# A change to a kernel

A Trainium2 kernel in raw Bass. Each change is traced through the code before it is run; then its result is given, and at the end why.

## The inputs

From the reference program:

~~~python
kernel_name = 'mk_sandwich_d1_jaxref_r4_909d2b'
~~~

The reference program's inputs, by name, type and shape:

~~~text
L0_attn_x: float32 [8, 512, 256]
L0_attn_Wqkv: float32 [768, 256]
L0_attn_bqkv: float32 [768]
L0_attn_Wout: float32 [256, 256]
L0_attn_bout: float32 [256]
L0_attn_Wimp: float32 [1, 256]
L0_attn_bimp: float32 [1]
L0_attn_Walpha: float32 [16, 256]
L0_attn_balpha: float32 [16]
L0_attn_spike_threshold: float32 []
L0_attn_log_k: float32 [16]
L0_attn_qk_scale: float32 []
L0_ffn_Wr: float32 [8, 256]
L0_ffn_W1: float32 [8, 256, 1024]
L0_ffn_b1: float32 [8, 1024]
L0_ffn_Wo: float32 [1024, 256]
L0_ffn_bo: float32 [256]
L0_ffn_gamma: float32 [256]
L0_ffn_beta: float32 [256]
~~~

## The kernel

This version passes the check below. Parts that the changes do not touch are left out, as marked.

~~~python
import numpy as np
import concourse.bass as bass
from concourse import mybir
from contextlib import ExitStack
F32 = mybir.dt.float32
BF16 = mybir.dt.bfloat16
I32 = mybir.dt.int32
U32 = mybir.dt.uint32
ALU = mybir.AluOpType
ACT = mybir.ActivationFunctionType
AXX = mybir.AxisListType.X
P = 128
B, T, C = 8, 512, 256
H, D = 16, 16
E, FF = 8, 1024
NT = T // P
CC = C // P
FC = FF // P
TOK = B * T
TILES = TOK // P
HG = 4
G = H // HG
QKV = 3 * C
# ... lines 24 to 37 stand in the diff
FB = -2.952890362403119
FC0 = 17.482113414249277
FSCALE = 0.42046220252761046
YMIN = float(np.log1p(0.5e-6))
SINH = [1.0 / 6, 1.0 / 120, 1.0 / 5040, 1.0 / 362880, 1.0 / 39916800, 1.0 / 6227020800]
def inverse_sqrt(nc, link, out, v, t):
    link(nc.vector.tensor_scalar(t.bitcast(I32), v.bitcast(I32), 1, None, ALU.logical_shift_right))
    link(nc.vector.tensor_scalar(out.bitcast(I32), t.bitcast(I32), -1.0, float(0x5F3759DF), ALU.mult, ALU.add))
    for _ in range(3):
        link(nc.vector.scalar_tensor_tensor(out=t, in0=v, scalar=-0.5, in1=out, op0=ALU.mult, op1=ALU.mult))
        link(nc.vector.tensor_tensor(t, t, out, ALU.mult))
        link(nc.vector.scalar_tensor_tensor(out=out, in0=t, scalar=1.5, in1=out, op0=ALU.add, op1=ALU.mult))
def units_of_group():
    out = []
    for h in (0, 2):
        for k in (h, h + 1):
            out.append([(k, 0, 0, P), (k, 2, P, 3 * P)])
            out.append([(k, 3, 0, 4 * P)])
        out.append([(h, 1, 0, 2 * P), (h + 1, 1, 2 * P, 2 * P)])
    return out
UNITS = [(g, u) for g in range(G) for u in units_of_group()]
UG = len(UNITS) // G
NU = len(UNITS)
def sandwich_kernel(nc, x, w_all, b_all, wout_t, bout, thr, log_k, qk_scale, wr_t, w1, b1, wo, bo, gamma, beta, out):
    ctx = ExitStack()
    with ctx:
        def sb(name, shape, dt=F32):
# ... lines 65 to 71 stand in the diff
            cleared.append(s.num)
            return s
        def clear_all():
            assert cleared == list(range(cleared[0], cleared[0] + len(cleared)))
            nc.all_engine_barrier(sems_to_clear=range(cleared[0], cleared[-1] + 1))
        def bc(ap, shape):
            return ap.broadcast_to(shape)
        PSH = ctx.enter_context(nc.psum_tensor("banks", [P, 8 * 512], F32))
        bank = [PSH[:, 512 * i:512 * (i + 1)] for i in range(8)]
        MB, EB, PTB = (0, 1), (2, 3), (4, 5)
        BA, BB = 6, 7
        ident = sb("ident", [P, P])
        ident_bf = sb("ident_bf", [P, P], BF16)
        mask_bf = sb("mask_bf", [P, P], BF16)
        ones = sb("ones", [P, P])
        lower = sb("lower", [P, P])
        wall = sb("wall", [P, CC, COLS])
        ball = sb("ball", [P, COLS])
        woutT = sb("woutT", [P, CC, C])
        boutB = sb("boutB", [P, C])
        wrT = sb("wrT", [P, CC, E])
# ... lines 93 to 98 left out
        iota_i = sb("iota_i", [P, 64], I32)
        iota_e = sb("iota_e", [P, E])
        iota_k = sb("iota_k", [P, BLOCKS])
        iota_cap = sb("iota_cap", [P, E])
        iota_p = sb("iota_p", [P, 1])
        pid_i = sb("pid_i", [P, 1], I32)
        cap_i = sb("cap_i", [P, E], I32)
        fill = sb("fill", [P, ROW])
        base = sb("base", [P, E])
        idcol = sb("idcol", [P, NT], I32)
        xs_d = nc.dram_tensor("xs_scratch", ((E * CAPB + 1) * P, ROW), F32, kind="Internal").ap()
# ... lines 110 to 154 left out
        s_hTc = sem("hT_copied")
        s_lg = sem("router_logits_ready")
        s_oh = sem("onehot_ready")
        s_rank = sem("ranks_ready")
        s_pos = sem("slots_ready")
        s_id = sem("numbers_ready")
        s_hb = sem("expert_h_biased")
        s_ehT = sem("expert_h_transposed")
        s_ehTc = sem("expert_hT_copied")
        s_up = sem("expert_up_ready")
        s_gelu = sem("gelu_ready")
        s_down = sem("expert_down_ready")
        s_sum = sem("down_read")
        s_n1 = sem("first_norm_ready")
# ... lines 169 to 175 stand in the diff
            @block.sync
            def _(sp):
                for c in range(CC):
                    sp.dma_start(wall[:, c, :], w_all[c * P:(c + 1) * P, :]).then_inc(s_w, 16)
                    sp.dma_start(woutT[:, c, :], wout_t[c * P:(c + 1) * P, :]).then_inc(s_w, 16)
                    sp.dma_start(wrT[:, c, :], wr_t[c * P:(c + 1) * P, :]).then_inc(s_w, 16)
                sp.dma_start(ball[:, :], b_all.partition_broadcast(P)).then_inc(s_w, 16)
                sp.dma_start(boutB[:, :], bout.partition_broadcast(P)).then_inc(s_w, 16)
                sp.dma_start(thrB[:, :], thr.partition_broadcast(P)).then_inc(s_w, 16)
                sp.dma_start(logk[:, :], log_k.partition_broadcast(P)).then_inc(s_w, 16)
                sp.dma_start(qks[:, :], qk_scale.partition_broadcast(P)).then_inc(s_w, 16)
                sp.wait_ge(s_fillset, 1)
                sp.dma_start(xs_d[E * CAPB * P:(E * CAPB + 1) * P, :], fill[:, :]).then_inc(s_fill, 16)
                sp.wait_ge(s_w, NW)
                sp.wait_ge(s_fill, 16)
            @block.gpsimd
            def _(pool):
# ... lines 193 to 197 left out
                nc.gpsimd.memset(fill[:, 0:2 * C], 0.0)
                nc.gpsimd.memset(fill[:, 2 * C:ROW].bitcast(I32), TOK).then_inc(s_fillset, 1)
                nc.gpsimd.memset(ones[:, :], 1.0)
                nc.gpsimd.memset(ident[:, :], 0.0)
                nc.gpsimd.memset(ident_bf[:, :], 0.0)
                link(nc.gpsimd.memset(mask_bf[:, :], 0.0))
                nc.gpsimd.affine_select(out=ident[:, :], in_=ident[:, :], compare_op=ALU.not_equal, fill=1.0,
# ... lines 205 to 213 left out
                nc.gpsimd.iota(cap_i[:, :], pattern=[[CAPB * P, E]], base=0, channel_multiplier=0)
                link(nc.gpsimd.iota(iota_i[:, 0:BLOCKS], pattern=[[1, BLOCKS]], base=0, channel_multiplier=0))
                nc.gpsimd.tensor_copy(iota_k[:, :], iota_i[:, 0:BLOCKS])
                nc.gpsimd.tensor_copy(iota_e[:, :], iota_i[:, 0:E])
# ... lines 218 to 230 left out
            def _(dve):
# ... lines 232 to 240 left out
                link(nc.vector.tensor_scalar(safe[:, :], safe[:, :], 1.0, None, ALU.add))
# ... lines 242 to 244 left out
                link(nc.vector.scalar_tensor_tensor(out=lk2[:, :], in0=logk[:, :], scalar=0.0, in1=gcoef[:, :],
                                                    op0=ALU.max, op1=ALU.add))
                link(nc.vector.tensor_scalar(lk2[:, :], lk2[:, :], 1e-6, None, ALU.add))
# ... lines 248 to 251 left out
        def ab(name, shape, dt=F32):
            return actx.enter_context(nc.sbuf_tensor(name, shape, dt))
        x_sb = ab("x_sb", [P, NT, C])
        xnT = ab("xnT", [P, CC, T])
        xnT2 = ab("xnT2", [P, CC, T])
# ... lines 257 to 287 left out
        ytok = ab("ytok", [P, NT, C])
        ob = ab("ob", [P, NT, C])
        xrow = ab("xrow", [P, NT, ROW])
        lgs = ab("lgs", [P, NT, E])
# ... lines 292 to 294 left out
        onehot = ab("onehot", [P, NT, E])
        run = ab("run", [P, NT, E])
        posf = ab("posf", [P, NT])
        pos = ab("pos", [P, NT], I32)
# ... lines 299 to 313 left out
        def batch_of(b):
            one = x_v[b:b + 1] if isinstance(b, int) else x_v[bass.ds(b, 1)]
# ... lines 316 to 327 left out
        def turn(b, units, head, tail):
            preps = (list(range(1, G)) if units else []) + ([G] if head else [])
            prev = tail
            def now(k, lag):
                return units if k >= lag else prev
            def done(u, lag):
                if u < 0 and not prev:
                    return 0
                return max(u + lag + 1, 0) if prev else u + 1
            def finished(g):
                return g + 1 + (1 if prev else 0)
# ... lines 339 to 341 left out
            with nc.Block() as block:
                @block.sync
                def _(sp):
                    if head:
                        sp.dma_start(x_sb[:, :, :], batch_of(b + 1)).then_inc(s_x, 16)
                    if tail:
                        sp.dma_start(xrow[:, :, 0:C], batch_of(b - 1)).then_inc(s_xr, 16)
                @block.vector
                def _(dve):
# ... lines 351 to 362 left out
                    def row_scale(eps):
                        link(nc.vector.tensor_scalar(vare[:, :], mv[:, :, 1], eps, None, ALU.add))
                        inverse_sqrt(nc, link, rstd[:, :], vare[:, :], rtmp[:, :])
                    def normalise(dst_of, rows_of, signal):
                        for j in range(NT):
                            last = nc.vector.tensor_scalar(dst_of(j), rows_of(j), mv[:, j, 0:1], rstd[:, j:j + 1],
                                                           ALU.subtract, ALU.mult)
                        last.then_inc(signal, 1)
                    def distance(u):
                        if done(u, T_LAG) > 0:
                            dve.wait_ge(s_t, done(u, T_LAG))
                        nc.vector.scalar_tensor_tensor(out=cR[u % RC][:, :], in0=yR[u % RY][:, :], scalar=YMIN,
                                                       in1=cR[u % RC][:, :], op0=ALU.max, op1=ALU.mult).then_inc(s_f, 1)
                    def scores(u):
                        dve.wait_ge(s_f, done(u, F_LAG))
                        if done(u, E_LAG) > 0:
                            dve.wait_ge(s_e, done(u, E_LAG))
                        for i, (h, t, off, w) in enumerate(unit_of(u)[1]):
                            last = nc.vector.tensor_tensor_reduce(
                                out=cR[u % RC][:, off:off + w], in0=cR[u % RC][:, off:off + w],
                                in1=bank[EB[u % 2]][:, off:off + w], scale=-1.0, scalar=3e38, op0=ALU.add,
                                op1=ALU.min, accum_out=nm[:, u % RC, i:i + 1])
                        last.then_inc(s_comb, 1)
                    def keep_probsT(u):
                        g, unit = unit_of(u)
                        if done(u, X_LAG) > 0:
                            dve.wait_ge(s_pt, done(u, X_LAG))
                        if u >= UG and u % UG == 0 and finished(g - 2) > 0:
                            dve.wait_ge(s_pv, finished(g - 2))
                        src = bank[PTB[u % 2]]
# ... lines 393 to 396 left out
                        else:
                            for h, t, off, w in unit:
                                at = t * (t + 1) // 2
                                last = nc.vector.tensor_copy(PT[g % 2][:, h, at:at + t + 1, :],
                                                             src[:, off:off + w].rearrange("p (j q) -> p j q", q=P))
                        last.then_inc(s_ptc, 1)
                    def heads(g):
                        dve.wait_ge(s_ovT, finished(g))
                        if g == 0 and tail:
                            dve.wait_ge(s_yT, CC)
                        v = bank[BA].rearrange("p (t h d) -> p t h d", t=NT, h=HG)
# ... lines 408 to 415 left out
                    x1_of = lambda j: xrow[:, j, 0:C]
                    h_of = lambda j: xrow[:, j, C:2 * C]
                    def tail_bias():
                        dve.wait_ge(s_o, NT)
                        nc.vector.tensor_tensor(ob[:, :, :], PSH[:, 512 * BA:512 * (BA + 2)].rearrange(
                            "p (t c) -> p t c", t=NT), bc(boutB[:, :].unsqueeze(1), [P, NT, C]),
                            ALU.add).then_inc(s_or, 1)
# ... lines 423 to 425 left out
                    def tail_norm():
                        row_scale(1e-5)
                        normalise(ob_of, ob_of, s_on)
# ... lines 429 to 432 left out
                    def tail_h():
                        normalise(h_of, x1_of, s_h)
# ... lines 435 to 469 left out
                    def head_bias(j):
# ... lines 471 to 474 left out
                        nc.vector.tensor_tensor(qkv[:, j, :], PSH[:, 512 * BA:512 * BA + COLS], ball[:, :],
                                                ALU.add).then_inc(s_qkv, 1)
# ... lines 477 to 564 left out
                def _(act):
                    def copy_operands_qe(g):
                        i, at = g % 2, preps.index(g)
                        if units and done(UG * (g - 1) - 1, E_LAG) > 0:
                            act.wait_ge(s_e, done(UG * (g - 1) - 1, E_LAG))
                        act.wait_ge(s_tokT, 3 * at + 1)
                        for h in range(HG):
                            rows = slice(2 * D * h, 2 * D * (h + 1))
                            last = nc.scalar.copy(Qz[i][rows, h, :], bank[BA][rows, :])
                        last.then_inc(s_evac, 1)
                        act.wait_ge(s_tokT, 3 * at + 2)
                        nc.scalar.copy(KE[i][:, :], bank[BB]).then_inc(s_evac, 1)
                    def copy_operands_m(g):
                        act.wait_ge(s_tokT, 3 * preps.index(g) + 3)
                        nc.scalar.copy(KM[g % 2][:, :], bank[BA]).then_inc(s_evac, 1)
                    def log(u):
                        act.wait_ge(s_m, done(u, 0))
                        if done(u - RY, F_LAG) > 0:
                            act.wait_ge(s_f, done(u - RY, F_LAG))
                        nc.scalar.activation(yR[u % RY][:, :], bank[MB[u % 2]], ACT.Ln, bias=0.5,
                                             scale=0.5).then_inc(s_ln, 1)
                    def square1(u):
                        act.wait_ge(s_ln, done(u, 0))
                        if done(u - RC, X_LAG) > 0:
                            act.wait_ge(s_pt, done(u - RC, X_LAG))
                        nc.scalar.activation(cR[u % RC][:, :], yR[u % RY][:, :], ACT.Square, bias=FA).then_inc(s_a, 1)
                    def square2(u):
                        if done(u, 0) > 0:
                            act.wait_ge(s_a, done(u, 0))
                        nc.scalar.activation(cR[u % RC][:, :], cR[u % RC][:, :], ACT.Square, bias=FB,
                                             scale=FS).then_inc(s_b, 1)
                    def probs(u):
                        if done(u, S_LAG) > 0:
                            act.wait_ge(s_comb, done(u, S_LAG))
# ... lines 599 to 602 left out
                    def copy_pv(g):
# ... lines 604 to 606 left out
                        nc.scalar.copy(ov[:, :], bank[BB]).then_inc(s_ov, 1)
                    def copy_transposed(dst, ready, done_):
                        for c in range(CC):
                            act.wait_ge(ready, c + 1)
                            nc.scalar.copy(dst[:, c, :], bank[BA + c]).then_inc(done_, 1)
                    for k in range(NU):
# ... lines 613 to 628 left out
                        if head and k == 26:
# ... lines 630 to 632 left out
                            nc.scalar.activation(sqb[:, :, :, :].rearrange("p t n d -> p t (n d)"),
                                                 qkv[:, :, 0:2 * C], ACT.Square).then_inc(s_sq, 1)
# ... lines 635 to 641 left out
                def _(pool):
                    def part(col, g):
                        at = col + g % G * HG * D
# ... lines 645 to 647 left out
                    def build_q(g):
# ... lines 649 to 652 left out
                        if preps.index(g) >= 2:
                            pool.wait_ge(s_tokT, 3 * preps.index(g) - 3)
# ... lines 655 to 666 left out
                    def build_v(g):
# ... lines 668 to 671 left out
                        nc.gpsimd.tensor_copy(vaug[g % G][:, :, :, 0:D], part(2 * C, g)).then_inc(s_v, 1)
                    def difference(u):
                        if done(u, W_LAG) > 0:
                            pool.wait_ge(s_b, done(u, W_LAG))
                        nc.gpsimd.tensor_tensor(cR[u % RC][:, :], yR[u % RY][:, :], cR[u % RC][:, :],
                                                ALU.subtract).then_inc(s_d, 1)
                    def factor(u):
                        g, unit = unit_of(u)
                        if done(u, D_LAG) > 0:
                            pool.wait_ge(s_d, done(u, D_LAG))
# ... lines 682 to 686 left out
                    for k in range(NU):
                        if units and k == T_LAG:
# ... lines 689 to 691 left out
                            nc.gpsimd.tensor_scalar(gaF[:, :, :], ga_next[:, :, :], FC0, 0.0, ALU.mult,
                                                    ALU.add).then_inc(s_ga, 1)
# ... lines 694 to 696 left out
                        if now(k, D_LAG):
                            difference(k - D_LAG)
                        if tail and k == 3:
                            nc.gpsimd.tensor_copy(xrow[:, :, 2 * C].bitcast(I32), idcol[:, :]).then_inc(s_id, 1)
                        if tail and k == 17:
                            pool.wait_ge(s_on, 1)
                            pool.wait_ge(s_xr, 16)
                            nc.gpsimd.tensor_tensor(xrow[:, :, 0:C], xrow[:, :, 0:C], ob[:, :, :],
                                                    ALU.add).then_inc(s_x1, 1)
                        if tail and k == 36:
# ... lines 707 to 709 left out
                            for j in range(NT):
                                pool.indirect_dma_start(
                                    out=xs_d, out_offset=bass.IndirectOffsetOnAxis(ap=pos[:, j:j + 1], axis=0),
                                    in_=xrow[:, j, :], in_offset=None).then_inc(s_sent, 16)
                        for first, build in ((0, build_q), (1, build_k), (2, build_v)):
                            g = BUILD_AT.get(k - first)
# ... lines 716 to 720 left out
                def _(pe):
                    def transpose_into(dst, src):
                        for j in range(NT):
                            last = nc.tensor.transpose(bank[dst][:, j * P:(j + 1) * P],
                                                       src[:, j, :, :].rearrange("p h d -> p (h d)"), ident[:, :])
                        last.then_inc(s_tokT, 1)
                    def transpose_operands_qe(g):
                        at = preps.index(g)
                        pe.wait_ge(s_tok, 6 * (at + 1))
                        if at >= 1:
                            pe.wait_ge(s_evac, 3 * at)
                        if g == 1 and head:
                            pe.wait_ge(s_xnT, CC)
# ... lines 734 to 737 left out
                        if g >= 3 and units:
# ... lines 739 to 743 left out
                    def transpose_operands_m(g):
                        pe.wait_ge(s_evac, 3 * preps.index(g) + 1)
                        transpose_into(BA, tokM[g % 2])
                    def lorentz(u):
# ... lines 748 to 750 left out
                        if done(u - 2, 0) > 0:
                            pe.wait_ge(s_ln, done(u - 2, 0))
                        for h, t, off, w in unit:
                            last = nc.tensor.matmul(bank[MB[u % 2]][:, off:off + w],
# ... lines 755 to 757 left out
                    def dots(u):
                        g, unit = unit_of(u)
                        if done(u - 2, S_LAG) > 0:
                            pe.wait_ge(s_comb, done(u - 2, S_LAG))
                        for h, t, off, w in unit:
                            dst = bank[EB[u % 2]]
# ... lines 764 to 768 left out
                    def transpose_probs(u):
                        if done(u, P_LAG) > 0:
                            pe.wait_ge(s_p, done(u, P_LAG))
                        if done(u - 2, K_LAG) > 0:
                            pe.wait_ge(s_ptc, done(u - 2, K_LAG))
                        for j in range(4):
                            last = nc.tensor.transpose(bank[PTB[u % 2]][:, j * P:(j + 1) * P],
                                                       cR[u % RC][:, j * P:(j + 1) * P], ident[:, :])
                        last.then_inc(s_pt, 1)
                    def values(g):
                        if g >= 1:
                            pe.wait_ge(s_v, g)
                        if done(UG * (g + 1) - 1, K_LAG) > 0:
                            pe.wait_ge(s_ptc, done(UG * (g + 1) - 1, K_LAG))
                        if units:
                            pe.wait_ge(s_evac, 3 * (g + 1) + 2 if g + 2 in preps else 3 * len(preps))
                        for t in range(NT):
                            for j in range(t + 1):
                                for h in range(HG):
                                    last = nc.tensor.matmul(bank[BB][2 * D * h:2 * D * (h + 1), t * P:(t + 1) * P],
# ... lines 789 to 793 left out
                    def transpose_values(g):
                        pe.wait_ge(s_ov, finished(g))
                        if units:
# ... lines 797 to 799 left out
                        for j in range(NT):
                            last = nc.tensor.transpose(bank[BA][:, j * P:(j + 1) * P], ov[:, j * P:(j + 1) * P],
                                                       ident[:, :])
                        last.then_inc(s_ovT, 1)
                    def transpose_rows(rows_of, signal):
                        for c in range(CC):
                            for j in range(NT):
                                last = nc.tensor.transpose(bank[BA + c][:, j * P:(j + 1) * P],
                                                           rows_of(j)[:, c * P:(c + 1) * P], ident[:, :])
                            last.then_inc(signal, 1)
                    def project_out():
                        pe.wait_ge(s_yTc, CC)
                        for j in range(NT):
                            for c in range(CC):
                                last = nc.tensor.matmul(bank[BA + j // 2][:, (j % 2) * C:(j % 2 + 1) * C],
                                                        xnT2[:, c, j * P:(j + 1) * P], woutT[:, c, :],
                                                        start=(c == 0), stop=(c == CC - 1))
                            last.then_inc(s_o, 1)
                    def route():
                        pe.wait_ge(s_hTc, CC)
                        for j in range(NT):
                            for c in range(CC):
                                last = nc.tensor.matmul(bank[BA][:, j * E:(j + 1) * E], xnT2[:, c, j * P:(j + 1) * P],
                                                        wrT[:, c, :], start=(c == 0), stop=(c == CC - 1))
                        last.then_inc(s_lg, 1)
                    def rank():
                        pe.wait_ge(s_oh, 1)
                        oh = onehot[:, :, :].rearrange("p i e -> p (i e)")
                        nc.tensor.matmul(bank[BA][:, 64:64 + NT * E], lower[:, :], oh, start=True, stop=True)
                        nc.tensor.matmul(bank[BA][:, 128:128 + NT * E], ones[:, :], oh, start=True,
                                         stop=True).then_inc(s_rank, 1)
                    def project(j):
                        pe.wait_ge(s_xnT, CC)
                        if j == 0 and units:
# ... lines 834 to 836 left out
                        for dst, c0, c1 in ((BA, 0, 512), (BB, 512, COLS)):
                            for c in range(CC):
                                last = nc.tensor.matmul(bank[dst][:, 0:c1 - c0], xnT[:, c, j * P:(j + 1) * P],
                                                        wall[:, c, c0:c1], start=(c == 0), stop=(c == CC - 1))
                        last.then_inc(s_proj, 1)
                    for k in range(NU):
                        if units:
                            lorentz(k)
                        if now(k, E_LAG):
                            dots(k - E_LAG)
                        if now(k, X_LAG):
# ... lines 848 to 852 left out
                        if prev and k == 7:
                            values(-1)
                        if prev and k == 9:
                            transpose_values(-1)
                        if units and k in (17, 27, 37):
                            values(k // UG - 1)
                        if units and k in (19, 29, 39):
# ... lines 860 to 870 left out
                        if tail and k == 31:
                            pe.wait_ge(s_h, 1)
                            if units:
# ... lines 874 to 876 left out
                            transpose_rows(lambda j: xrow[:, j, C:2 * C], s_hT)
# ... lines 878 to 882 left out
        turn(-1, units=False, head=True, tail=False)
        turn(0, units=True, head=True, tail=False)
        with nc.Fori(1, B - 1) as b:
            turn(b, units=True, head=True, tail=True)
        turn(B - 1, units=True, head=False, tail=True)
        turn(B, units=False, head=False, tail=True)
        actx.close()
        woS = sb("woS", [P, FC, C])
        boB = sb("boB", [P, C])
        gaB = sb("gaB", [P, C])
        beB = sb("beB", [P, C])
        block_row = sb("block_row", [P, BLOCKS], I32)
        block_expert = sb("block_expert", [P, BLOCKS], I32)
        cnt = sb("cnt", [P, E])
        cnt_i = sb("cnt_i", [P, E], I32)
        nblk = sb("nblk", [P, E])
        ends = [sb(f"ends{i}", [P, E]) for i in range(2)]
        cmp = sb("cmp", [P, BLOCKS, E])
        ebf = sb("ebf", [P, BLOCKS])
        stf = sb("stf", [P, BLOCKS])
        pad_f = sb("pad_f", [P, E])
        pad_i = sb("pad_i", [P, E], I32)
        with nc.Block() as block:
            @block.sync
            def _(sp):
                sp.dma_start(woS[:, :, :], wo.rearrange("(f p) c -> p f c", p=P)).then_inc(s_w, 16)
                for dst, src in ((boB, bo), (gaB, gamma), (beB, beta)):
                    sp.dma_start(dst[:, :], src.partition_broadcast(P)).then_inc(s_w, 16)
                sp.wait_ge(s_w, 64)
            @block.vector
            def _(dve):
# ... lines 914 to 918 left out
                link(nc.vector.tensor_scalar(pad_f[:, :], base[:, :], iota_p[:, 0:1], None, ALU.add))
                nc.vector.tensor_copy(pad_i[:, :], pad_f[:, :]).then_inc(s_pos, 1)
                link(nc.vector.scalar_tensor_tensor(out=cnt[:, :], in0=base[:, :], scalar=float(P - 1),
                                                    in1=iota_cap[:, :], op0=ALU.add, op1=ALU.subtract))
# ... lines 923 to 927 left out
                while s < E:
                    nc.vector.tensor_copy(ends[z][:, 0:s], ends[a][:, 0:s])
                    link(nc.vector.tensor_tensor(ends[z][:, s:E], ends[a][:, s:E], ends[a][:, 0:E - s], ALU.add))
                    a, z, s = z, a, 2 * s
                link(nc.vector.tensor_tensor(cmp[:, :, :], bc(ends[a][:, :].unsqueeze(1), [P, BLOCKS, E]),
                                             bc(iota_k[:, :].unsqueeze(2), [P, BLOCKS, E]), ALU.is_le))
                link(nc.vector.reduce_sum(ebf[:, :], cmp[:, :, :], AXX))
                link(nc.vector.tensor_tensor(cmp[:, :, :], cmp[:, :, :],
                                             bc(nblk[:, :].unsqueeze(1), [P, BLOCKS, E]), ALU.mult))
                link(nc.vector.reduce_sum(stf[:, :], cmp[:, :, :], AXX))
                link(nc.vector.tensor_tensor(stf[:, :], iota_k[:, :], stf[:, :], ALU.subtract))
                link(nc.vector.scalar_tensor_tensor(out=stf[:, :], in0=ebf[:, :], scalar=float(E), in1=stf[:, :],
                                                    op0=ALU.is_lt, op1=ALU.mult))
                link(nc.vector.scalar_tensor_tensor(out=stf[:, :], in0=ebf[:, :], scalar=float(CAPB), in1=stf[:, :],
                                                    op0=ALU.mult, op1=ALU.add))
                nc.vector.tensor_copy(block_row[:, :], stf[:, :])
                link(nc.vector.tensor_scalar(ebf[:, :], ebf[:, :], float(E - 1), None, ALU.min))
                link(nc.vector.tensor_copy(block_expert[:, :], ebf[:, :]))
            @block.gpsimd
            def _(pool):
                pool.wait_ge(s_pos, 1)
                for e in range(E):
                    pool.indirect_dma_start(out=xs_d, out_offset=bass.IndirectOffsetOnAxis(ap=pad_i[:, e:e + 1], axis=0),
                                            in_=fill[:, :], in_offset=None).then_inc(s_pad, 16)
                pool.wait_ge(s_pad, 16 * E)
        clear_all()
        w1_v = w1.rearrange("e (c p) f -> e p c f", p=P)
# ... lines 955 to 963 stand in the diff
        hid = [sb(f"hid{i}", [P, FC, P]) for i in range(2)]
        acc = [sb(f"acc{i}", [P, BG, C]) for i in range(2)]
        res = [sb(f"res{i}", [P, BG, C]) for i in range(2)]
        ids = [sb(f"ids{i}", [P, BG], I32) for i in range(2)]
        e6 = sb("e6", [P, BG, 6])
        emv = sb("emv", [P, BG, 2])
# ... lines 970 to 997 stand in the diff
                    def link(ins):
                        n[0] += 1
                        ins.then_inc(s_dve, 1)
                        dve.wait_ge(s_dve, n[0])
                    def normalise(a, eps, signal):
                        for j in range(BG):
                            last = nc.vector.bn_stats(e6[:, j, :], a[:, j, :])
                        link(last)
                        for j in range(BG):
                            last = nc.vector.bn_aggr(emv[:, j, :], e6[:, j, :])
                        link(last)
                        link(nc.vector.tensor_scalar(eva[:, :], emv[:, :, 1], eps, None, ALU.add))
                        inverse_sqrt(nc, link, ers[:, :], eva[:, :], etm[:, :])
                        for j in range(BG):
# ... lines 1012 to 1105 stand in the diff
                    def link(ins):
# ... lines 1107 to 1151 stand in the diff
    from concourse import mybir as _mybir
    from concourse.bass_utils import run_bass_kernel_spmd as _run
    a = {k: _np.asarray(v) for k, v in inputs.items()}
    tr = lambda m: _np.ascontiguousarray(_np.swapaxes(m, -1, -2))
    laid = [
        ("x", a["L0_attn_x"]),
        ("w_all", _np.ascontiguousarray(_np.concatenate(
            [tr(a["L0_attn_Wqkv"]), tr(a["L0_attn_Walpha"]), tr(a["L0_attn_Wimp"])], axis=1))),
        ("b_all", _np.concatenate([a["L0_attn_bqkv"], a["L0_attn_balpha"], a["L0_attn_bimp"]])),
        ("wout_t", tr(a["L0_attn_Wout"])),
        ("bout", a["L0_attn_bout"]),
        ("thr", a["L0_attn_spike_threshold"].reshape(1)),
        ("log_k", a["L0_attn_log_k"]),
        ("qk_scale", a["L0_attn_qk_scale"].reshape(1)),
# ... lines 1166 to 1179 left out
    args.append(nc.dram_tensor("out_x", (B, T, C), F32, kind="ExternalOutput").ap())
# ... lines 1181 to 1183 left out
~~~

## The check

Each version is built for the chip and then run in the instruction-level simulator with its race detector on. The run must end, and the outputs must be finite and agree with the reference within bounds. A version can fail by a data race, a semaphore race, a deadlock, NaN or inf, wrong values, a read of memory that it has not written, or a refusal by the build. The simulator fills memory that was never written with NaN and refuses most reads of bytes that still belong to an earlier tile.

## Change 1, to the kernel above

~~~diff
--- before.py
+++ after.py
@@ -24,14 +24,13 @@
 COLS = QKV + H + 1
 NQK = 2 * H
 SLOTS = TOK // P + E - 1
-BG = 4
-PER_ITER = 20
-ITERS = -(-SLOTS // PER_ITER)
-BLOCKS = ITERS * PER_ITER
+BG = 5
+NB = 2 * BG
+TURNS = -(-SLOTS // NB)
+BLOCKS = TURNS * NB
 CAPB = TOK // P + 1
 ROW = 2 * C + 1
-RR = 2 * BG
-RW = 3
+RW = BG
 MASKED = -1e30
 FA = 2.5069359320797613
 FS = 0.02068334648608328
@@ -65,7 +64,7 @@
             return ctx.enter_context(nc.sbuf_tensor(name, shape, dt))
         s_sent = ctx.enter_context(nc.semaphore("rows_sent"))
         s_pad = ctx.enter_context(nc.semaphore("empty_rows_sent"))
-        s_out = [ctx.enter_context(nc.semaphore(f"rows_out_{i}")) for i in range(2)]
+        s_out = ctx.enter_context(nc.semaphore("rows_out"))
         cleared = []
         def sem(name):
             s = ctx.enter_context(nc.semaphore(name))
@@ -169,7 +168,7 @@
         s_gb = sem("gamma_beta_ready")
         s_n2 = sem("second_norm_ready")
         s_res = sem("expert_rows_ready")
-        s_rows = [sem(f"rows_loaded_{i}") for i in range(RR)]
+        s_rows = [sem(f"rows_loaded_{i}") for i in range(NB)]
         s_w1 = [sem(f"expert_loaded_{i}") for i in range(RW)]
         NW = 16 * (3 * CC + 5)
         with nc.Block() as block:
@@ -955,9 +954,8 @@
         b1_v = b1.rearrange("e (f p) -> e p f", p=P)
         xs_v = xs_d.rearrange("(k p) c -> k p c", p=P)
         out_v = out.rearrange("b t c -> (b t) c")
-        NG = PER_ITER // BG
-        rows = [sb(f"rows{i}", [P, ROW]) for i in range(RR)]
-        hb = [sb(f"hb{i}", [P, C]) for i in range(RR)]
+        rows = [sb(f"rows{i}", [P, ROW]) for i in range(NB)]
+        hb = [sb(f"hb{i}", [P, C]) for i in range(RW)]
         w1S = [sb(f"w1S{i}", [P, CC, FF]) for i in range(RW)]
         b1S = [sb(f"b1S{i}", [P, FC]) for i in range(RW)]
         hnT = [sb(f"hnT{i}", [P, CC, P]) for i in range(2)]
@@ -970,28 +968,53 @@
         ers = sb("ers", [P, BG])
         eva = sb("eva", [P, BG])
         etm = sb("etm", [P, BG])
-        with nc.Fori(0, ITERS) as it:
+        ROWS_LAG = 2
+        UP_LAG = 3
+        DOWN_LAG = 4
+        NORM_AT = (BG - 1 + DOWN_LAG, NB - 1 + DOWN_LAG)
+        def expert_turn(it, units, prev):
+            def now(k, lag):
+                return units if k >= lag else prev
+            def done(u, lag):
+                if u < 0 and not prev:
+                    return 0
+                return max(u + lag + 1, 0) if prev else u + 1
+            def group_at(k, after):
+                for g in range(2):
+                    at = NORM_AT[g] + after
+                    if at == k and units or at == k + NB and prev:
+                        return g
+                return None
+            def groups_done(g, after):
+                at = NORM_AT[g] + after
+                if at < NB:
+                    return 1 if units else 0
+                first = [x for x in range(2) if NORM_AT[x] + after >= NB]
+                return first.index(g) + 1 if prev else 0
             with nc.Block() as block:
                 @block.sync
                 def _(sp):
-                    for k in range(PER_ITER):
-                        i = k % RR
-                        if k >= RR:
-                            sp.wait_ge(s_res, (k - RR) // BG + 1)
-                            sp.wait_ge(s_ehT, k - RR + 1)
-                        at = sp.value_load(block_row[0:1, bass.ds(it * PER_ITER + k, 1)], min_val=0, max_val=E * CAPB)
-                        sp.dma_start(rows[i][:, :], xs_v[bass.ds(at, 1)].rearrange("o p c -> p (o c)")
-                                     ).then_inc(s_rows[i], 16)
+                    for k in range(NB if units else 0):
+                        if prev:
+                            sp.wait_ge(s_res, k // BG + 1)
+                        at = sp.value_load(block_row[0:1, bass.ds(it * NB + k, 1)], min_val=0, max_val=E * CAPB)
+                        sp.dma_start(rows[k][:, :], xs_v[bass.ds(at, 1)].rearrange("o p c -> p (o c)")
+                                     ).then_inc(s_rows[k], 16)
                         i = k % RW
-                        if k >= RW:
-                            sp.wait_ge(s_up, k - RW + 1)
-                            sp.wait_ge(s_gelu, 2 * (k - RW + 1))
-                        e = sp.value_load(block_expert[0:1, bass.ds(it * PER_ITER + k, 1)], min_val=0, max_val=E - 1)
+                        if done(k - RW, UP_LAG) > 0:
+                            sp.wait_ge(s_up, done(k - RW, UP_LAG))
+                            sp.wait_ge(s_gelu, 2 * done(k - RW, UP_LAG))
+                        e = sp.value_load(block_expert[0:1, bass.ds(it * NB + k, 1)], min_val=0, max_val=E - 1)
                         sp.dma_start(w1S[i][:, :, :], w1_v[bass.ds(e, 1)].rearrange("o p c f -> p (o c) f")
                                      ).then_inc(s_w1[i], 16)
                         with nc.allow_non_contiguous_dma("an expert's bias, a column per chunk"):
                             sp.dma_start(b1S[i][:, :], b1_v[bass.ds(e, 1)].rearrange("o p f -> p (o f)")
                                          ).then_inc(s_w1[i], 16)
+                    if units:
+                        for k in range(NB):
+                            sp.wait_ge(s_rows[k], 16)
+                        for i in range(RW):
+                            sp.wait_ge(s_w1[i], 32 * (NB // RW))
                 @block.vector
                 def _(dve):
                     n = [0]
@@ -1012,94 +1035,98 @@
                             last = nc.vector.tensor_scalar(a[:, j, :], a[:, j, :], emv[:, j, 0:1], ers[:, j:j + 1],
                                                            ALU.subtract, ALU.mult)
                         last.then_inc(signal, 1)
-                    def add_down(k):
-                        g, j = k // BG, k % BG
-                        dve.wait_ge(s_down, k + 1)
-                        dve.wait_ge(s_hb, k + 1)
-                        if j == 0 and g >= 2:
-                            dve.wait_ge(s_res, g - 1)
-                        nc.vector.tensor_tensor(acc[g % 2][:, j, :], bank[4 + k % 2][:, 0:C], hb[k % RR][:, :],
+                    def add_down(u):
+                        g, j = u % NB // BG, u % BG
+                        dve.wait_ge(s_down, done(u, DOWN_LAG))
+                        if done(u, ROWS_LAG) > 0:
+                            dve.wait_ge(s_hb, done(u, ROWS_LAG))
+                        if u >= 0 and j == 0 and prev:
+                            dve.wait_ge(s_res, g + 1)
+                        nc.vector.tensor_tensor(acc[g][:, j, :], bank[4 + u % 2][:, 0:C], hb[u % RW][:, :],
                                                 ALU.add).then_inc(s_sum, 1)
                     def first_norm(g):
-                        dve.wait_ge(s_sum, BG * (g + 1))
-                        normalise(acc[g % 2], 1e-12, s_n1)
+                        u = (g + 1) * BG - 1
+                        dve.wait_ge(s_sum, done(u if NORM_AT[g] < NB else u - NB, DOWN_LAG))
+                        normalise(acc[g], 1e-12, s_n1)
                     def second_norm(g):
-                        dve.wait_ge(s_gb, g + 1)
-                        normalise(acc[g % 2], 1e-5, s_n2)
-                    for k in range(PER_ITER):
-                        add_down(k)
-                        if k % BG == 1 and k > BG:
-                            second_norm(k // BG - 1)
-                        if k % BG == BG - 1:
-                            first_norm(k // BG)
-                    second_norm(NG - 1)
+                        if groups_done(g, 1) > 0:
+                            dve.wait_ge(s_gb, groups_done(g, 1))
+                        normalise(acc[g], 1e-5, s_n2)
+                    for k in range(NB):
+                        if now(k, DOWN_LAG):
+                            add_down(k - DOWN_LAG)
+                        if group_at(k, 0) is not None:
+                            first_norm(group_at(k, 0))
+                        if group_at(k, 2) is not None:
+                            second_norm(group_at(k, 2))
                 @block.scalar
                 def _(act):
-                    def copy_hT(k):
-                        act.wait_ge(s_ehT, k + 1)
-                        if k >= 2:
-                            act.wait_ge(s_up, k - 1)
-                        nc.scalar.copy(hnT[k % 2][:, :, :],
-                                       bank[6 + k % 2][:, 0:CC * P].rearrange("p (c q) -> p c q", c=CC)
+                    def copy_hT(u):
+                        act.wait_ge(s_ehT, done(u, ROWS_LAG))
+                        if done(u - 2, UP_LAG) > 0:
+                            act.wait_ge(s_up, done(u - 2, UP_LAG))
+                        nc.scalar.copy(hnT[u % 2][:, :, :],
+                                       bank[6 + u % 2][:, 0:CC * P].rearrange("p (c q) -> p c q", c=CC)
                                        ).then_inc(s_ehTc, 1)
-                    def gelu(k):
-                        i = k % RW
-                        act.wait_ge(s_w1[i], 32 * (k // RW + 1))
-                        if k >= 2:
-                            act.wait_ge(s_down, k - 1)
+                    def gelu(u):
+                        i = u % RW
+                        act.wait_ge(s_up, done(u, UP_LAG))
+                        if u >= 0:
+                            act.wait_ge(s_w1[i], 32 * (u // RW + 1))
+                        if done(u - 2, DOWN_LAG) > 0:
+                            act.wait_ge(s_down, done(u - 2, DOWN_LAG))
                         for half in range(2):
-                            act.wait_ge(s_up, k + 1)
                             for f in range(half * FC // 2, (half + 1) * FC // 2):
-                                at = 1024 * (k % 2) + P * f
-                                last = nc.scalar.activation(hid[k % 2][:, f, :], PSH[:, at:at + P], ACT.Gelu,
+                                at = 1024 * (u % 2) + P * f
+                                last = nc.scalar.activation(hid[u % 2][:, f, :], PSH[:, at:at + P], ACT.Gelu,
                                                             bias=b1S[i][:, f:f + 1])
                             last.then_inc(s_gelu, 1)
-                    copy_hT(0)
-                    for k in range(PER_ITER):
-                        if k + 1 < PER_ITER:
-                            copy_hT(k + 1)
-                        gelu(k)
+                    for k in range(NB):
+                        if now(k, ROWS_LAG):
+                            copy_hT(k - ROWS_LAG)
+                        if now(k, UP_LAG):
+                            gelu(k - UP_LAG)
                 @block.tensor
                 def _(pe):
-                    def turn_rows(k):
-                        i = k % RR
-                        pe.wait_ge(s_rows[i], 16 * (k // RR + 1))
-                        if k >= 2:
-                            pe.wait_ge(s_ehTc, k - 1)
+                    def turn_rows(u):
+                        if u >= 0:
+                            pe.wait_ge(s_rows[u], 16)
+                        if done(u - 2, ROWS_LAG) > 0:
+                            pe.wait_ge(s_ehTc, done(u - 2, ROWS_LAG))
                         for c in range(CC):
-                            last = nc.tensor.transpose(bank[6 + k % 2][:, c * P:(c + 1) * P],
-                                                       rows[i][:, C + c * P:C + (c + 1) * P], ident[:, :])
+                            last = nc.tensor.transpose(bank[6 + u % 2][:, c * P:(c + 1) * P],
+                                                       rows[u % NB][:, C + c * P:C + (c + 1) * P], ident[:, :])
                         last.then_inc(s_ehT, 1)
-                    def up(k):
-                        i = k % RW
-                        pe.wait_ge(s_ehTc, k + 1)
-                        pe.wait_ge(s_w1[i], 32 * (k // RW + 1))
-                        if k >= 2:
-                            pe.wait_ge(s_gelu, 2 * (k - 1))
+                    def up(u):
+                        i = u % RW
+                        if done(u, ROWS_LAG) > 0:
+                            pe.wait_ge(s_ehTc, done(u, ROWS_LAG))
+                        if u >= 0:
+                            pe.wait_ge(s_w1[i], 32 * (u // RW + 1))
+                        if done(u - 2, UP_LAG) > 0:
+                            pe.wait_ge(s_gelu, 2 * done(u - 2, UP_LAG))
                         for f in range(FC):
-                            at = 1024 * (k % 2) + P * f
+                            at = 1024 * (u % 2) + P * f
                             for c in range(CC):
                                 last = nc.tensor.matmul(PSH[:, at:at + P], w1S[i][:, c, f * P:(f + 1) * P],
-                                                        hnT[k % 2][:, c, :], start=(c == 0), stop=(c == CC - 1))
+                                                        hnT[u % 2][:, c, :], start=(c == 0), stop=(c == CC - 1))
                         last.then_inc(s_up, 1)
-                    def down(k):
-                        if k >= 2:
-                            pe.wait_ge(s_sum, k - 1)
+                    def down(u):
+                        if done(u - 2, DOWN_LAG) > 0:
+                            pe.wait_ge(s_sum, done(u - 2, DOWN_LAG))
+                        if done(u, UP_LAG) > 0:
+                            pe.wait_ge(s_gelu, 2 * done(u, UP_LAG))
                         for f in range(FC):
-                            if f % (FC // 2) == 0:
-                                pe.wait_ge(s_gelu, 2 * k + 1 + f // (FC // 2))
-                            last = nc.tensor.matmul(bank[4 + k % 2][:, 0:C], hid[k % 2][:, f, :], woS[:, f, :],
+                            last = nc.tensor.matmul(bank[4 + u % 2][:, 0:C], hid[u % 2][:, f, :], woS[:, f, :],
                                                     start=(f == 0), stop=(f == FC - 1))
                         last.then_inc(s_down, 1)
-                    turn_rows(0)
-                    turn_rows(1)
-                    up(0)
-                    for k in range(PER_ITER):
-                        if k + 2 < PER_ITER:
-                            turn_rows(k + 2)
-                        if k + 1 < PER_ITER:
-                            up(k + 1)
-                        down(k)
+                    for k in range(NB):
+                        if now(k, UP_LAG):
+                            up(k - UP_LAG)
+                        if now(k, ROWS_LAG):
+                            turn_rows(k - ROWS_LAG)
+                        if now(k, DOWN_LAG):
+                            down(k - DOWN_LAG)
                 @block.gpsimd
                 def _(pool):
                     n = [0]
@@ -1107,45 +1134,49 @@
                         n[0] += 1
                         ins.then_inc(s_pool, 1)
                         pool.wait_ge(s_pool, n[0])
-                    def add_bias(k):
-                        pool.wait_ge(s_rows[k % RR], 16 * (k // RR + 1))
-                        if k >= RR:
-                            pool.wait_ge(s_sum, k - RR + 1)
-                        nc.gpsimd.tensor_tensor(hb[k % RR][:, :], rows[k % RR][:, C:2 * C], boB[:, :],
+                    def add_bias(u):
+                        if u >= 0:
+                            pool.wait_ge(s_rows[u], 16)
+                        if done(u - RW, DOWN_LAG) > 0:
+                            pool.wait_ge(s_sum, done(u - RW, DOWN_LAG))
+                        nc.gpsimd.tensor_tensor(hb[u % RW][:, :], rows[u % NB][:, C:2 * C], boB[:, :],
                                                 ALU.add).then_inc(s_hb, 1)
                     def gamma_beta(g):
-                        a = acc[g % 2][:, :, :]
-                        pool.wait_ge(s_n1, g + 1)
+                        a = acc[g][:, :, :]
+                        if groups_done(g, 0) > 0:
+                            pool.wait_ge(s_n1, groups_done(g, 0))
                         link(nc.gpsimd.tensor_tensor(a, a, bc(gaB[:, :].unsqueeze(1), [P, BG, C]), ALU.mult))
                         nc.gpsimd.tensor_tensor(a, a, bc(beB[:, :].unsqueeze(1), [P, BG, C]), ALU.add).then_inc(s_gb, 1)
                     def send(g):
-                        pool.wait_ge(s_n2, g + 1)
-                        if g >= 2:
-                            pool.wait_ge(s_out[g % 2], it * (16 * BG * ((NG + 1 - g % 2) // 2)) + 16 * BG * (g // 2))
+                        if groups_done(g, 2) > 0:
+                            pool.wait_ge(s_n2, groups_done(g, 2))
                         for j in range(BG):
-                            r = rows[(g * BG + j) % RR]
-                            nc.gpsimd.tensor_tensor(res[g % 2][:, j, :], acc[g % 2][:, j, :], r[:, 0:C], ALU.add)
+                            r = rows[g * BG + j]
+                            nc.gpsimd.tensor_tensor(res[g][:, j, :], acc[g][:, j, :], r[:, 0:C], ALU.add)
                         for j in range(BG):
-                            r = rows[(g * BG + j) % RR]
-                            last = nc.gpsimd.tensor_copy(ids[g % 2][:, j:j + 1], r[:, 2 * C:ROW].bitcast(I32))
+                            r = rows[g * BG + j]
+                            last = nc.gpsimd.tensor_copy(ids[g][:, j:j + 1], r[:, 2 * C:ROW].bitcast(I32))
                         last.then_inc(s_res, 1)
-                        pool.wait_ge(s_res, g + 1)
+                        pool.wait_ge(s_res, groups_done(g, 3))
                         for j in range(BG):
                             pool.indirect_dma_start(
-                                out=out_v, out_offset=bass.IndirectOffsetOnAxis(ap=ids[g % 2][:, j:j + 1], axis=0),
-                                in_=res[g % 2][:, j, :], in_offset=None, bounds_check=TOK - 1,
-                                oob_is_err=False).then_inc(s_out[g % 2], 16)
-                    for k in range(min(RR, PER_ITER)):
-                        add_bias(k)
-                    for g in range(NG):
-                        gamma_beta(g)
-                        send(g)
-                        for k in range(RR + g * BG, min(RR + (g + 1) * BG, PER_ITER)):
-                            add_bias(k)
-                    for i in range(2):
-                        share = (NG + 1 - i) // 2
-                        pool.wait_ge(s_out[i], it * (16 * BG * share) + 16 * BG * share)
+                                out=out_v, out_offset=bass.IndirectOffsetOnAxis(ap=ids[g][:, j:j + 1], axis=0),
+                                in_=res[g][:, j, :], in_offset=None, bounds_check=TOK - 1,
+                                oob_is_err=False).then_inc(s_out, 16)
+                    for k in range(NB):
+                        if group_at(k, 3) is not None:
+                            send(group_at(k, 3))
+                        if now(k, ROWS_LAG):
+                            add_bias(k - ROWS_LAG)
+                        if group_at(k, 1) is not None:
+                            gamma_beta(group_at(k, 1))
+                    if prev:
+                        pool.wait_ge(s_out, it * (16 * NB))
             clear_all()
+        expert_turn(0, units=True, prev=False)
+        with nc.Fori(1, TURNS) as it:
+            expert_turn(it, units=True, prev=True)
+        expert_turn(TURNS, units=False, prev=True)
 def kernel(**inputs):
     import numpy as _np
     import concourse.bacc as _bacc
~~~

### Trace

1. Hunks in order.
 - Constants: `BG` 4→5, `NB` = 10, `SLOTS` = 32+7 = 39, `TURNS` = 4, `BLOCKS` = 40 (was 2·20 = 40), `RW` 3→5, `RR` gone.
 - `s_out` becomes one semaphore, outside `cleared`.
 - `s_rows` has 10 entries and `s_w1` 5.
 - Buffers: `rows` 8→10, `hb` 8→5, `w1S`/`b1S` 3→5, and `acc`/`res`/`ids` gain a fifth column.
 - The loop becomes `expert_turn(0)`, a `Fori(1, 4)` and `expert_turn(4)`, with lags: rows 2, up 3, down 4, norms at k = 8 and 13.
 - sp, dve, act, pe and pool are rewritten around `done`, `group_at` and `groups_done`.

2. Space. `w1S` is 2·1024·4 = 8192 bytes a slot, so two more add 16384. `rows` adds 2·2052 and `hb` drops 3·1024. `acc` and `res` add 4·1024. Net growth is about 21.5 KB.
 Printed expert-phase sizes: w1S 40960, rows 20520, hb 5120, hnT 2·1024, hid 2·4096, acc 10240, res 10240, woS 8192; about 105 KB. Persistent: wall 2·785·4 = 6280, ball 3140, woutT 2048, fill 2052 and small tiles, about 20 KB. `actx.close()` released the attention buffers first. About 125 KB is under the 208 KiB which the Trainium skill's SBUF page gives as usable.

3. Semaphore clearing. `cleared` must be contiguous, and `s_rows`, `s_w1` are made with `sem` last. `s_out` is made before `cleared = []`, beside `s_sent` and `s_pad`, so it is not reset and accumulates. Growth is 16·10 per turn.

4. Turn bookkeeping with `prev`. Every turn starts from zero, and `done(u, lag)` for prev is u+lag+1. At loop position k an engine handles u = k−lag, so the count after it is k+1. For `prev=False` the count is u+1. With `units=False`, work runs only for k < lag and the count is again k+1. These agree.

5. Turn 0 on pe. k=2: `turn_rows(0)` waits `s_rows[0]` ≥ 16. k=3: `up(0)` waits `s_ehTc` ≥ 1, `s_w1[0]` ≥ 32, then `turn_rows(1)`. k=4: `up(1)`, `turn_rows(2)` with `s_ehTc` ≥ done(0)=1, `down(0)` with `s_gelu` ≥ 2. act at k=2 does `copy_hT(0)`, at k=3 `copy_hT(1)` then `gelu(0)`. `copy_hT(1)` needs `s_ehT` 2, from `turn_rows(1)`, which follows `up(0)` on pe; no cycle. `up(1)` needs `s_ehTc` 2. The last position k=9 does up(6), turn_rows(7), down(5). Rows 8, 9 remain for the next turn, as do up 7–9 and down 6–9.

6. Steady turn on pe. k=0: `up(-3)`: done(-3,2)=0, so no wait; hnT for u=-3 was copied in the earlier turn, since u+10=7 and `copy_hT(7)` ran at k=9. `s_gelu` for u−2=-5: done = -1 → 0, no wait; ended by the barrier. `turn_rows(-2)`: `rows[8]`, loaded and waited by sp's `wait_ge(s_rows[k], 16)` before the Block and clear. `down(-4)`: gelu(6) ran in the earlier turn. k=1: `up(-2)` waits `s_ehTc` ≥ 1, hnT[0] from `copy_hT(-2)`. `down(-3)` waits `s_gelu` ≥ 2·done(-3,3)=2. Parities u%2 agree because 10 is even; u%5 agrees because 10 is a multiple of 5.

7. Does sp overwrite live tiles in a steady turn? `rows[k]`, k<5, waits `s_res` ≥ 1, and k≥5 waits `s_res` ≥ 2. Which sends occur in the turn: `send` at NORM_AT+3 = 11 and 16, so k=1 for group 0 and k=6 for group 1, both in the next turn. The first `s_res` is group 0, the second group 1. Rows 8, 9 are read by `turn_rows(-2)`, `turn_rows(-1)` at k=0, 1 and by `add_bias(-2)`, `add_bias(-1)`; rows 8, 9 belong to group 1. Send(1) waits second norm, which needs down of 9, whose up needs that transposition, and `add_down` waits `s_hb`. Closed transitively. For rows 0–4, turn_rows and add_bias were all in the earlier turn.

8. Weights. `w1S[k%5]` at k=0 replaces u=-5: done(-5,3) = max(-1,0) = 0, no wait; u=-5 is slot 5, whose up ran at k=8 of the earlier turn. k=1 replaces u=-4, slot 6, up at k=9: done 0. k=2 replaces -3: waits `s_up` ≥ 1 and `s_gelu` ≥ 2. k=7 replaces u=2: done = 6, up(2) at k=5, the sixth. Right. Ends: slots 5–9 are loaded before the turn ends, `32*(NB//RW)` = 64 per slot.
 A semaphore race on `s_w1[i]`: load k and load k+5 share it, and DMA increments arrive per engine. `wait 32` for u<5 while load u+5 is in flight? Load k+5 waits `s_up` ≥ done(k), and up(k) itself waited 32. Two DMAs share the first 32, but all 32 are needed. Closed.

9. sp deadlock question: in the steady turn sp at k=0 waits `s_res` ≥ 1. pool's `send(0)` at k=1 follows add_bias(-2) at k=0, which waits `s_sum` for u−5=-7: done(-7,4) = -2 → 0. Then `send(0)` waits `s_n2` ≥ groups_done(0,2): at = 10 ≥ NB; first = [0,1], gives 1. dve reaches second_norm(0) at k=0, where group_at(0,2): 10 == 0+10. It waits `s_gb`: groups_done(0,1): at=9 <NB, returns 1 if units. 

10. That value is the matter to follow. `clear_all()` zeroes `s_gb` at each turn's end, and `second_norm(0)` runs at dve k=0 of a `prev` turn (10 == 0+10). Its `gamma_beta(0)` is at 8+1 = 9, hence in the earlier turn; its increment has been cleared. The right count at that point would be 0, but `return 1 if units else 0` gives 1 in turn 1, so dve executes `wait_ge(s_gb, 1)`.

11. Who can raise `s_gb` in turn 1? pool calls `gamma_beta(1)` at k=4 (14 == 4+10) and `gamma_beta(0)` at k=9.
 - `gamma_beta(1)` stands behind pool's k=1 `send(0)`, which waits `s_n2` ≥ 1. `s_n2` is first raised by `second_norm(0)`, the very call held on dve.
 - Besides that, `gamma_beta(1)` waits `s_n1` ≥ 1 from `first_norm(1)` at dve k=3, after the held call.
 Thus dve waits for pool and pool for dve. sp also stays at `wait_ge(s_res, 1)`. The cycle does not depend on timing.

12. Is turn 1 reached? Turn 0 on dve: `add_down(0)` at k=4 to `add_down(5)` at k=9, `first_norm(0)` at k=8 with `s_sum` ≥ done(4) = 5, which five add_downs supply. pool at k=7 `add_bias(5)` waits `s_sum` ≥ 1; at k=9 `gamma_beta(0)` waits `s_n1` ≥ 1, true after `first_norm(0)`. sp's loads 5–9 wait `s_up` up to 5, and up(4) is at pe k=7. `gelu(6)` waits `s_down` ≥ 5, and down(4) is at pe k=8. act k=9 runs `copy_hT(7)` then `gelu(6)`; both are fed. Turn 0 ends.
 Its PSUM use is separate: up in banks 0–3, down in 4–5, transposes in 6–7, each reuse held by `s_gelu`, `s_sum` or `s_ehTc`. `acc[0]` is read by pool only after `s_n1`. No race appears there.

13. A further count. In a steady turn `gamma_beta(0)` at k=9 waits `s_n1` ≥ groups_done(0,0) = 1, though `first_norm(1)` at k=3 already supplies 1 and `first_norm(0)` at k=8 is the second. That would let pool touch `acc[0]` early, a possible race. It lies at k=9 of turn 1, beyond the held wait, so it is not met.

14. Remaining: `pool.wait_ge(s_out, it*(16*NB))` at turn `it` expects 160·it, and sends by then total 10·it DMAs of 16; consistent. The last turn has `units=False`, where `groups_done(0,1)` is 0.

15. Weighing: the certain fault is the wait for `s_gb` at the head of turn 1, met on every schedule before the early `s_n1` wait could matter. The forecast is that turn 0 completes, then dve and pool hold each other for ever.

Verdict before the run: it deadlocks (chance of passing: 3 in 100).

### Result

The version deadlocked.

~~~text
DeadlockException: Deadlock detected!
simulate(): machine quiescent with 27 timeline(s) still parked — deadlock:
  core 0 I-8279: parked on SemWait { wait: SyncWait { sync_type: semaphore, id: 162, ant_name: Some("gamma_beta_ready"), wait_mode: sem_ge_imm, wait_value: Some(1), wait_reg: None }, receive_overhead_ns: 7 }
  core 0 I-8501: parked on SemWait { wait: SyncWait { sync_type: semaphore, id: 155, ant_name: Some("expert_h_transposed"), wait_mode: sem_ge_imm, wait_value: Some(3), wait_reg: None }, receive_overhead_ns: 4 }
  core 0 I-8686: parked on SemWait { wait: SyncWait { sync_type: semaphore, id: 165, ant_name: Some("rows_loaded_0"), wait_mode: sem_ge_imm, wait_value: Some(16), wait_reg: None }, receive_overhead_ns: 12 }
[cut]
~~~

## Trying a fix

Steps 10 and 11 found this fault: `gamma_beta_ready` at 1 is dve's `second_norm(0)`, while `expert_h_transposed` at 3 and `rows_loaded_0` at 16 are act and pe starved behind it. The list is cut. `groups_done` needs 0 there, and 2 for step 13's `s_n1` wait.

~~~diff
--- before.py
+++ after.py
@@ -988,7 +988,9 @@
             def groups_done(g, after):
                 at = NORM_AT[g] + after
+                first = [x for x in range(2) if NORM_AT[x] + after >= NB]
+                if at + 1 == NB:
+                    return 0
                 if at < NB:
-                    return 1 if units else 0
-                first = [x for x in range(2) if NORM_AT[x] + after >= NB]
+                    return 1 + (len(first) if prev else 0)
                 return first.index(g) + 1 if prev else 0
             with nc.Block() as block:
~~~

Only `groups_done(0, 1)` meets `at + 1 == NB`; its producer precedes the turn's barrier, so no wait is needed. `gamma_beta(0)` now asks for 1 in turn 0 and 2 in a steady turn, matching `first_norm(1)` at k=3 and `first_norm(0)` at k=8. The later group waits keep their counts, and no space is added. The remaining risk is a fault in the steady or last turn, or in a left-out line, that the deadlock hid. Chance of passing: 86 in 100.

The patched version passed the check.

The check passed with both the held wait and the early count taken out; no run tested the `s_n1` count alone, and the patched version was not run on a chip. The patch cures the fault and gives up no overlap. Its `at + 1 == NB` is tied to these lags: `groups_done(g, 3)` is called at its own position, so a group whose `send` fell at `NB - 1` would get 0. A condition in `second_norm` could serve instead.

## Why change 1 failed

The rule comes from the code: a wait in a turn on a semaphore that `clear_all()` resets may count only increments made since the last reset. `s_out` is not reset, so its waits count the sends of earlier turns as well. Before the change the expert groups' waits on `s_n1`, `s_gb` and `s_n2` kept to the rule, because one loop iteration held a group's norms, its `gamma_beta` and its `send`, and waited for `g + 1`.

The count that step 13 found follows a second rule. Where nothing else orders the consumer after its producer, a wait must count every increment of its semaphore since the clear up to and including its own producer's, in the order of the turn, or another group's increment can satisfy it.

The same unmet wait would hang a chip (not run).

The trace in hindsight. The forecast of the trace was right. Step 10 decided it by setting position 9 in the earlier turn against the wait at position 0, and step 11 closed the cycle.

Step 3's "Growth is 16·10 per turn" overlooks `expert_turn(0)`, which sends nothing; step 14 counts correctly.

Step 13's second fault is real in the code but was not reached in the failing run. The patched version lacks it: `1 + (len(first) if prev else 0)` gives 2 in a steady turn, where `first` is `[1]`, and 1 in turn 0.

To carry over. When a loop is software-pipelined across turns that clear their semaphores, compare the turn in which each producer runs with the turn in which its consumer waits, and count only increments made since the clear, in the order they occur within that turn.
